# A change to a kernel

A Trainium2 kernel in Tile. Each change is traced through the code before it is run; then its result is given, and at the end why.

## The inputs

From the reference program:

~~~python
kernel_name = 'mk_adaln_ffn_d1_seqx_r2_e0f863'
~~~

The reference program's inputs, by name, type and shape:

~~~text
x: float32 [16, 512, 512]
itok_B_0_2: int32 [16]
L0_cond_W1: float32 [512, 128]
L0_cond_b1: float32 [128]
L0_cond_v: float32 [128]
L0_ffn_ln_gamma: float32 [512]
L0_ffn_ln_beta: float32 [512]
L0_ffn_fc1_q: int32 [512, 2048]
L0_ffn_fc1_scales: float32 [4, 2048]
L0_ffn_fc1_bias: float32 [2048]
L0_ffn_fc2_q: int32 [2048, 512]
L0_ffn_fc2_scales: float32 [16, 512]
L0_ffn_fc2_bias: float32 [512]
~~~

## The kernel

This version passes the check below.

~~~python
from contextlib import ExitStack
import concourse.bass as bass
import concourse.tile as tile
from concourse import mybir
from concourse.masks import make_identity
from concourse._compat import with_exitstack
F32 = mybir.dt.float32
F32R = mybir.dt.float32r
I32 = mybir.dt.int32
AF = mybir.ActivationFunctionType
ALU = mybir.AluOpType
AX = mybir.AxisListType
PSUM = bass.MemoryType.PSUM
DRAM = bass.MemoryType.DRAM
BIG = 1.0e30
EPS = 1.0e-5
P = 128
LAG = 16
BURST = (30, 32)
SLOTS = {
    "t0": -4, "t1": 0, "t2": 4, "t3": 6,
    "xf0": -3, "xf1": 1, "xf2": 5, "xf3": 7,
    "xTh0": -2, "xTh1": 2, "xTh2": 6, "xTh3": 8,
    "xTl0": 0, "xTl1": 4, "xTl2": 7, "xTl3": 9,
    "cp0": 9, "cp1": 10, "cp2": 11, "cp3": 12,
    "th": 13, "sp": 14, "ms": 14, "sr": 15, "sa": 16, "pm": 16, "sm": 18, "sd": 18, "pen": 19, "m1": 20, "m2": 22, "cc": 23, "mx": 24, "sc": 26, "dg": 28,
    "xh0": 19, "xh1": 24, "xh2": 27, "xh3": 30,
    "xl0": 19, "xl1": 24, "xl2": 27, "xl3": 30,
    "exp": 29, "e1": 31, "zp": 33, "zf": 34, "zs": 34, "dh": 33, "dl": 36, "cs": 35, "cl": 38, "vf": 39, "vs": 40, "zq": 40, "zc": 41, "rr": 41,
    "vp0": 35, "vp1": 36, "vp2": 37, "vp3": 38,
    "up0": 42, "up1": 44, "up2": 46, "up3": 48,
    "u0": 43, "u1": 45, "u2": 47, "u3": 49,
    "bn0": 44, "bn1": 46, "bn2": 48, "bn3": 50,
    "kk": 51, "k2": 53,
    "hn0": 53, "hn1": 53, "hn2": 54, "hn3": 54,
    "ht0": 56, "ht1": 58, "ht2": 62, "ht3": 66,
    "hf0": 57, "hf1": 59, "hf2": 63, "hf3": 67,
    "hh0": 58, "hh1": 61, "hh2": 64, "hh3": 68,
    "hl0": 60, "hl1": 64, "hl2": 66, "hl3": 69,
    "xb0": 66, "xb1": 67, "xb2": 70, "xb3": 71,
    "rs0": 70, "rs1": 72, "rs2": 74, "rs3": 76,
}
@with_exitstack
def pooled_ffn_kernel(ctx, tc, x, itok, w1c, b1c, vc, gamma, beta, q1, s1, b1, q2, s2, b2, out):
    nc = tc.nc
    NB, S, D = x.shape
    A = w1c.shape[1]
    F = q1.shape[1]
    NC = S // P
    ND = D // P
    NF = F // P
    assert A == P and S == 512 and D == 512
    const = ctx.enter_context(tc.tile_pool(name="const", bufs=1))
    wpool = ctx.enter_context(tc.tile_pool(name="weights", bufs=1))
    sb = ctx.enter_context(tc.tile_pool(name="work", bufs=1))
    ps = ctx.enter_context(tc.tile_pool(name="psum", bufs=1, space=PSUM))
    dr = ctx.enter_context(tc.tile_pool(name="scratch", bufs=1, space=DRAM))
    V = nc.vector
    G = nc.gpsimd
    AC = nc.scalar
    PE = nc.tensor
    def tmp(name, n=512, dt=F32):
        return sb.tile([P, n], dt, tag="tmp", bufs=6, name=name)
    def misc(name):
        return ps.tile([P, 512], F32, tag="misc", bufs=1, name=name)
    xt = {}
    def load_x(b):
        xt[b] = [sb.tile([P, D], F32, tag="x", bufs=12, name=f"x_{b}_{c}") for c in range(NC)]
        for c in range(NC):
            nc.sync.dma_start(out=xt[b][c], in_=x[b, c * P:(c + 1) * P, :])
    load_x(0)
    ident = const.tile([P, P], F32, name="ident")
    make_identity(nc, ident)
    NR1 = ND * NF
    rows = tmp("rows")[:, 0:P]
    r0 = {}
    at = 0
    for name, ap, n in (("gamma", gamma, ND), ("beta", beta, ND), ("b1", b1, NF), ("b1c", b1c, 1), ("v", vc, 1)):
        nc.scalar.dma_start(out=rows[at:at + n, :], in_=ap.rearrange("(r p) -> r p", p=P))
        r0[name] = at
        at += n
    nc.scalar.dma_start(out=rows[at:at + NR1, :], in_=s1.rearrange("g (c p) -> (g c) p", p=P))
    r0["s1"] = at
    at += NR1
    tp = misc("tp")
    PE.transpose(tp[:, 0:at], rows[0:at, :], ident[0:at, 0:at])
    cols = const.tile([P, at], F32, name="cols")
    V.tensor_copy(cols, tp[:, 0:at])
    def col(name, i=0, n=1):
        return cols[:, r0[name] + i:r0[name] + i + n]
    rat1 = const.tile([P, (ND - 1) * NF], F32, name="rat1")
    V.reciprocal(rat1, col("s1", NF, (ND - 1) * NF))
    V.tensor_tensor(rat1, rat1, col("s1", 0, (ND - 1) * NF), ALU.mult)
    w1cf = [tmp(f"w1cf{g}") for g in range(1)]
    w1f = w1cf[0]
    nc.scalar.dma_start(out=w1f.rearrange("p (k a) -> p k a", k=ND), in_=w1c.rearrange("(k p) a -> p k a", p=P))
    wch = const.tile([P, ND * A], F32R, name="wch")
    wcl = const.tile([P, ND * A], F32R, name="wcl")
    V.tensor_copy(wch, w1f)
    V.tensor_tensor(wcl, w1f, wch.bitcast(F32), ALU.subtract)
    vrep = const.tile([P, P], F32, name="vrep")
    V.tensor_scalar(vrep, ident, 0.0, col("v"), ALU.mult, ALU.add)
    onesf = const.tile([P, 2], F32, name="onesf")
    G.memset(onesf, 1.0)
    ones = const.tile([P, 2], F32R, name="ones")
    V.tensor_copy(ones, onesf)
    K = const.tile([P, P], F32, name="K")
    K2 = const.tile([P, P], F32, name="K2")
    G.iota(K, pattern=[[-1, P]], base=0, channel_multiplier=1, allow_small_or_imprecise_dtypes=True)
    V.tensor_scalar(K2, K, 0.0, None, ALU.is_lt)
    V.tensor_scalar(K, K, 0.0, None, ALU.is_gt)
    V.tensor_tensor(K, K, K2, ALU.subtract)
    V.tensor_tensor(K2, K, K, ALU.mult)
    pf = const.tile([P, 8], F32, name="pf")
    G.iota(pf[:, 0:1], pattern=[[0, 1]], base=0, channel_multiplier=1, allow_small_or_imprecise_dtypes=True)
    V.tensor_scalar(pf[:, 1:2], pf[:, 0:1], 32.0, None, ALU.is_ge)
    for t in (64.0, 96.0):
        V.tensor_scalar(pf[:, 2:3], pf[:, 0:1], t, None, ALU.is_ge)
        V.tensor_tensor(pf[:, 1:2], pf[:, 1:2], pf[:, 2:3], ALU.add)
    V.scalar_tensor_tensor(pf[:, 3:4], pf[:, 1:2], -32.0, pf[:, 0:1], ALU.mult, ALU.add)
    j4 = const.tile([P, NC], F32, name="j4")
    G.iota(j4, pattern=[[1, NC]], base=0, channel_multiplier=0, allow_small_or_imprecise_dtypes=True)
    sel = const.tile([P, NC], F32, name="sel")
    V.tensor_scalar(sel, j4, pf[:, 3:4], None, ALU.is_equal)
    Lm = const.tile([P, NC], F32, name="Lm")
    Um = const.tile([P, NC], F32, name="Um")
    Rm = const.tile([P, NC], F32, name="Rm")
    V.tensor_scalar(Lm, j4, pf[:, 3:4], None, ALU.is_gt)
    V.tensor_scalar(Um, j4, pf[:, 3:4], None, ALU.is_lt)
    V.tensor_scalar(pf[:, 4:5], pf[:, 3:4], float(NC), None, ALU.is_lt)
    V.tensor_scalar(Um, Um, pf[:, 4:5], None, ALU.mult)
    V.tensor_tensor(Rm, Lm, Um, ALU.add)
    V.tensor_scalar(Rm, Rm, -BIG, BIG, ALU.mult, ALU.add)
    iti = const.tile([P, NB], I32, name="iti")
    nc.scalar.dma_start(out=iti, in_=itok.rearrange("(o n) -> o n", o=1).to_broadcast((P, NB)))
    gt = const.tile([P, NB], F32, name="gt")
    V.tensor_copy(gt, iti)
    is0 = const.tile([P, NB], F32, name="is0")
    is1 = const.tile([P, NB], F32, name="is1")
    isc = const.tile([P, NB], F32, name="isc")
    V.tensor_scalar(is0, gt, 0.0, None, ALU.is_equal)
    V.tensor_scalar(is1, gt, 1.0, None, ALU.is_equal)
    V.tensor_tensor(isc, is0, is1, ALU.add)
    al = const.tile([P, NB], F32, name="al")
    be = const.tile([P, NB], F32, name="be")
    kd = const.tile([P, NB], F32, name="kd")
    V.tensor_copy(kd, isc)
    V.tensor_scalar(isc, isc, -1.0, 1.0, ALU.mult, ALU.add)
    V.scalar_tensor_tensor(al, kd, 0.5, isc, ALU.mult, ALU.subtract)
    V.tensor_tensor(be, is0, is1, ALU.subtract)
    nL = const.tile([P, NB], F32, name="nL")
    nU = const.tile([P, NB], F32, name="nU")
    nD = const.tile([P, NB], F32, name="nD")
    kL = const.tile([P, NB], F32, name="kL")
    kU = const.tile([P, NB], F32, name="kU")
    V.tensor_scalar(nL, is1, -BIG, None, ALU.mult)
    V.tensor_scalar(nU, is0, -BIG, None, ALU.mult)
    V.tensor_scalar(nD, isc, -BIG, None, ALU.mult)
    V.tensor_scalar(kL, is1, -1.0, 1.0, ALU.mult, ALU.add)
    V.tensor_scalar(kU, is0, -1.0, 1.0, ALU.mult, ALU.add)
    V.tensor_scalar(al, al, BIG, None, ALU.mult)
    V.tensor_scalar(be, be, 0.5 * BIG, None, ALU.mult)
    V.tensor_scalar(isc, isc, BIG, None, ALU.mult)
    jn = const.tile([P, NC], F32, name="jn")
    G.iota(jn, pattern=[[P, NC]], base=0, channel_multiplier=1, allow_small_or_imprecise_dtypes=True)
    jr = const.tile([P, NC], F32, name="jr")
    V.tensor_scalar(jr, jn, -1.0, float(S - 1), ALU.mult, ALU.add)
    cnt = const.tile([P, NB * NC], F32, name="cnt")
    penc = const.tile([P, NB * NC], F32, name="penc")
    scr = const.tile([P, NB * NC], F32, name="scr")
    bc = lambda t: t.rearrange("p (b o) -> p b o", o=1).to_broadcast((P, NB, NC))
    cb = lambda t: t.rearrange("p (o c) -> p o c", o=1).to_broadcast((P, NB, NC))
    v3 = lambda t: t.rearrange("p (b c) -> p b c", c=NC)
    V.tensor_tensor(v3(cnt), cb(jn), bc(kL), ALU.mult)
    V.tensor_tensor(v3(scr), cb(jr), bc(kU), ALU.mult)
    V.tensor_tensor(cnt, cnt, scr, ALU.add)
    V.tensor_tensor(v3(cnt), v3(cnt), bc(kd), ALU.add)
    V.tensor_tensor(v3(penc), cb(Lm), bc(nL), ALU.mult)
    V.tensor_tensor(v3(scr), cb(Um), bc(nU), ALU.mult)
    V.tensor_tensor(penc, penc, scr, ALU.add)
    V.tensor_tensor(v3(penc), v3(penc), cb(Rm), ALU.subtract)
    b2h = const.tile([P, D], F32, name="b2h")
    nc.scalar.dma_start(out=b2h, in_=b2.rearrange("(o n) -> o n", o=1).to_broadcast((P, D)))
    G.tensor_scalar(b2h, b2h, 0.5, 0.0, ALU.mult, ALU.add)
    mhalf = const.tile([P, NC], F32, name="mhalf")
    G.memset(mhalf, -0.5)
    e1 = const.tile([P, NC * P], F32R, name="e1")
    G.memset(e1.bitcast(F32), 0.0)
    rho = wpool.tile([P, NF, D], F32, name="rho")
    Q1 = [[wpool.tile([P, 512], F32R, name=f"q1_{g}_{n}") for n in range(F // 512)] for g in range(ND)]
    Q2 = [wpool.tile([P, D], F32R, name=f"q2_{f}") for f in range(NF)]
    hh, hl = {}, {}
    def prep(b, slots, misc, H):
        X = xt[b]
        T = {}
        todo = []
        when = {}
        def op(name, deps, fn):
            at = max([slots[name]] + [when[d] for d in deps])
            when[name] = at
            todo.append((at, len(todo), name, fn))
        c4 = lambda ap: ap.rearrange("p (c l) -> p c l", c=NC)
        blk = lambda ap, c: ap[:, c * P:(c + 1) * P]
        def high(dst, src, eng=None):
            eng = eng or H
            if eng is G:
                G.tensor_scalar(dst, src, 1.0, 0.0, ALU.mult, ALU.add)
            elif eng is V:
                V.tensor_copy(dst, src)
            else:
                AC.copy(dst, src)
        def low(dst, src, hi, eng=V):
            eng.tensor_tensor(dst, src, hi.bitcast(F32), ALU.subtract)
        def ftile(name, dt=F32R):
            T[name] = sb.tile([P, D], dt, tag="xs", bufs=8, name=f"{name}_{b}")
            return T[name]
        def t2(name, n=512):
            T[name] = tmp(f"{name}_{b}", n)
            return T[name]
        def small(name, n, dt=F32):
            T[name] = sb.tile([P, n], dt, tag=name, bufs=2, name=f"{name}_{b}")
            return T[name]
        def bank(name):
            T[name] = misc(f"{name}_{b}")
            return T[name]
        for d in range(ND):
            def f(d=d):
                t = bank(f"t{d}")
                for c in range(NC):
                    PE.transpose(blk(t, c), blk(X[c], d), ident)
            op(f"t{d}", (), f)
            op(f"xf{d}", (f"t{d}",), lambda d=d: AC.copy(t2(f"xf{d}"), T[f"t{d}"]))
            op(f"xTh{d}", (f"xf{d}",), lambda d=d: high(ftile(f"xTh{d}"), T[f"xf{d}"]))
            op(f"xTl{d}", (f"xTh{d}",), lambda d=d: low(ftile(f"xTl{d}"), T[f"xf{d}"], T[f"xTh{d}"]))
        for d in range(ND):
            def f(d=d):
                cp = T["cp"] if d else bank("cp")
                PE.matmul(cp, blk(wch, d), T[f"xTh{d}"], start=d == 0, stop=False)
                PE.matmul(cp, blk(wcl, d), T[f"xTh{d}"], start=False, stop=False)
                PE.matmul(cp, blk(wch, d), T[f"xTl{d}"], start=False, stop=d == ND - 1)
            op(f"cp{d}", (f"xTl{d}",) + ((f"cp{d - 1}",) if d else ()), f)
        op("th", ("cp3",), lambda: AC.activation(t2("th"), T["cp"], AF.Tanh, bias=col("b1c")))
        op("sp", ("th",), lambda: PE.matmul(bank("sp"), vrep, T["th"], start=True, stop=True))
        def f():
            G.memset(t2("pm", 513)[:, 0:1], -BIG)
            G.memset(t2("sm", 513)[:, 512:513], -BIG)
        op("ms", ("sp",), f)
        op("sr", ("sp",), lambda: AC.copy(t2("sr"), T["sp"]))
        op("sa", ("sr",), lambda: AC.activation(t2("sa"), T["sp"], AF.Identity, bias=nD[:, b:b + 1]))
        op("pm", ("sr", "ms"), lambda: V.tensor_tensor_scan(T["pm"][:, 1:513], T["sr"], T["sr"], -BIG, ALU.max, ALU.max))
        op("sm", ("sr", "ms"), lambda: V.tensor_tensor_scan(T["sm"][:, 0:512][:, ::-1], T["sr"][:, ::-1], T["sr"][:, ::-1], -BIG, ALU.max, ALU.max))
        op("sd", ("sr",), lambda: G.affine_select(c4(t2("sd")), c4(T["sr"]), pattern=[[0, NC], [-1, P]], compare_op=ALU.is_equal, fill=0.0, base=0, channel_multiplier=1))
        def f():
            pen = sb.tile([P, P], F32, tag="pen", bufs=1, name=f"pen_{b}")
            T["pen"] = pen
            V.tensor_scalar(pen, K2, al[:, b:b + 1], isc[:, b:b + 1], ALU.mult, ALU.add)
            V.scalar_tensor_tensor(pen, K, be[:, b:b + 1], pen, ALU.mult, ALU.add)
        op("pen", (), f)
        op("m1", ("pm", "sa"), lambda: V.scalar_tensor_tensor(T["sa"], T["pm"][:, 0:512], nL[:, b:b + 1], T["sa"], ALU.add, ALU.max))
        op("m2", ("sm", "m1"), lambda: V.scalar_tensor_tensor(T["sa"], T["sm"][:, 1:513], nU[:, b:b + 1], T["sa"], ALU.add, ALU.max))
        op("cc", ("m2",), lambda: G.tensor_tensor(c4(t2("cc")), c4(T["sa"]), penc[:, b * NC:(b + 1) * NC].rearrange("p (c o) -> p c o", o=1).to_broadcast((P, NC, P)), ALU.subtract))
        op("dg", ("m2", "pen"), lambda: V.tensor_tensor(c4(t2("dg")), c4(T["sa"]), T["pen"].rearrange("p (o l) -> p o l", o=1).to_broadcast((P, NC, P)), ALU.add))
        def f():
            mx = small("mx", 24)
            V.tensor_reduce(mx[:, 4:8], c4(T["sr"]), AX.X, ALU.max)
            V.tensor_tensor(mx[:, 16:20], mx[:, 4:8], sel, ALU.mult)
            V.tensor_reduce(mx[:, 20:21], mx[:, 16:20], AX.X, ALU.add)
        op("mx", ("sr",), f)
        def f():
            mx = T["mx"]
            V.tensor_reduce(mx[:, 0:4], c4(T["sd"]), AX.X, ALU.add)
            V.tensor_tensor(mx[:, 8:12], mx[:, 0:4], mx[:, 4:8], ALU.subtract)
        op("sc", ("sd", "mx"), f)
        for c in range(NC):
            op(f"xh{c}", (f"cp{c}",), lambda c=c: high(ftile(f"xh{c}"), X[c]))
            op(f"xl{c}", (f"xh{c}",), lambda c=c: low(ftile(f"xl{c}"), X[c], T[f"xh{c}"], G))
        def f():
            mx, cc, dg = T["mx"], T["cc"], T["dg"]
            AC.activation(mx[:, 12:16], mx[:, 8:12], AF.Exp)
            AC.activation(cc, cc, AF.Exp, bias=mx[:, 20:21], scale=-1.0)
            for c in range(NC):
                AC.activation(blk(dg, c), blk(dg, c), AF.Exp, bias=mx[:, c:c + 1], scale=-1.0)
        op("exp", ("sc", "cc", "dg"), f)
        e13 = lambda r: e1[:, r * 32:r * 32 + 3 * (P + 1) + 1:P + 1]
        def f():
            ex = T["mx"][:, 12:16]
            for r in range(3):
                V.tensor_copy(e13(r), ex)
            V.tensor_tensor(e13(3), ex, e13(0).bitcast(F32), ALU.subtract)
        op("e1", ("exp",), f)
        def f():
            zp = bank("zp")
            for c in range(NC):
                PE.matmul(zp[:, 0:2], blk(e1, c), ones, start=c == 0, stop=c == NC - 1)
        op("zp", ("e1",), f)
        op("zf", ("zp",), lambda: AC.copy(small("zf", 2), T["zp"][:, 0:2]))
        def f():
            zs, zf = small("zs", 2, F32R), T["zf"]
            V.tensor_copy(zs, zf)
            low(zs[64:96, :], zf[64:96, :], zs[64:96, :])
        op("zs", ("zf",), f)
        def one(name, dt=F32R):
            T[name] = sb.tile([P, S], dt, tag=name, bufs=1, name=f"{name}_{b}")
            return T[name]
        op("dh", ("exp",), lambda: high(one("dh"), T["dg"]))
        op("dl", ("dh",), lambda: low(one("dl"), T["dg"], T["dh"]))
        op("cs", ("exp",), lambda: high(one("cs"), T["cc"]))
        op("cl", ("cs",), lambda: low(T["cs"][32:64, :], T["cc"][32:64, :], T["cs"][32:64, :]))
        for c in range(NC):
            def f(c=c):
                vp = T["vp"] if c else bank("vp")
                PE.matmul(vp, blk(e1, c), T[f"xh{c}"], start=c == 0, stop=False)
                PE.matmul(vp, blk(e1, c), T[f"xl{c}"], start=False, stop=c == NC - 1)
            op(f"vp{c}", ("e1", f"xl{c}") + ((f"vp{c - 1}",) if c else ()), f)
        op("vf", ("vp3",), lambda: AC.copy(t2("vf"), T["vp"]))
        def f():
            vs, vf = one("vs"), T["vf"]
            high(vs, vf, V)
            low(vs[64:96, :], vf[64:96, :], vs[64:96, :])
        op("vs", ("vf",), f)
        def f():
            zq = bank("zq")
            for c in range(NC):
                z2 = zq[:, 2 * c:2 * c + 2]
                PE.matmul(z2, blk(T["dh"], c), ones, start=True, stop=False)
                PE.matmul(z2, blk(T["dl"], c), ones, start=False, stop=False)
                PE.matmul(z2, blk(T["cs"], c), T["zs"], start=False, stop=True)
        op("zq", ("dl", "cl", "zs"), f)
        op("zc", ("zq",), lambda: AC.copy(small("zc", 8), T["zq"][:, 0:8]))
        def f():
            sm4 = small("sm4", 12)
            V.tensor_tensor(sm4[:, 0:4], T["zc"][:, 0:8:2], cnt[:, b * NC:(b + 1) * NC], ALU.mult)
            V.reciprocal(sm4[:, 0:4], sm4[:, 0:4])
        op("rr", ("zc",), f)
        for c in range(NC):
            def f(c=c):
                up = bank(f"up{c}")
                PE.matmul(up, blk(T["dh"], c), T[f"xh{c}"], start=True, stop=False)
                PE.matmul(up, blk(T["dl"], c), T[f"xh{c}"], start=False, stop=False)
                PE.matmul(up, blk(T["dh"], c), T[f"xl{c}"], start=False, stop=False)
                PE.matmul(up, blk(T["cs"], c), T["vs"], start=False, stop=True)
            op(f"up{c}", ("dl", "cl", "vs", f"xl{c}"), f)
            op(f"u{c}", (f"up{c}",), lambda c=c: AC.copy(t2(f"u{c}"), T[f"up{c}"]))
            def f(c=c):
                mv = T["mv"] if c else small("mv", 2 * NC)
                bs = sb.tile([P, 6], F32, tag="bs", bufs=2, name=f"bs_{b}_{c}")
                V.bn_stats(bs, T[f"u{c}"])
                V.bn_aggr(mv[:, 2 * c:2 * c + 2], bs)
            op(f"bn{c}", (f"u{c}",) + ((f"bn{c - 1}",) if c else ()), f)
        def f():
            sm4 = T["sm4"]
            rr, r2, kk = sm4[:, 0:4], sm4[:, 4:8], sm4[:, 8:12]
            V.tensor_tensor(r2, rr, rr, ALU.mult)
            V.tensor_tensor(r2, r2, T["mv"][:, 1:8:2], ALU.mult)
            V.tensor_scalar(r2, r2, EPS, None, ALU.add)
            G.tensor_tensor(kk, r2, mhalf, ALU.pow)
        op("kk", ("rr", "bn3"), f)
        op("k2", ("kk",), lambda: V.tensor_tensor(T["sm4"][:, 8:12], T["sm4"][:, 8:12], T["sm4"][:, 0:4], ALU.mult))
        for c in range(NC):
            op(f"hn{c}", ("k2",), lambda c=c: V.tensor_scalar(ftile(f"hn{c}", F32), T[f"u{c}"], T["mv"][:, 2 * c:2 * c + 1], T["sm4"][:, 8 + c:9 + c], ALU.subtract, ALU.mult))
        hh[b], hl[b] = [None] * ND, [None] * ND
        for d in range(ND):
            def f(d=d):
                t = bank(f"ht{d}")
                for c in range(NC):
                    PE.transpose(blk(t, c), blk(T[f"hn{c}"], d), ident)
            op(f"ht{d}", ("hn0", "hn1", "hn2", "hn3"), f)
            op(f"hf{d}", (f"ht{d}",), lambda d=d: AC.activation(t2(f"hf{d}"), T[f"ht{d}"], AF.Identity, scale=col("gamma", d)))
            def f(d=d):
                hh[b][d] = sb.tile([P, S], F32R, tag="hh", bufs=5, name=f"hh_{b}_{d}")
                high(hh[b][d], T[f"hf{d}"])
            op(f"hh{d}", (f"hf{d}",), f)
            def f(d=d):
                hl[b][d] = sb.tile([P, S], F32R, tag="hl", bufs=5, name=f"hl_{b}_{d}")
                low(hl[b][d], T[f"hf{d}"], hh[b][d])
            op(f"hl{d}", (f"hh{d}",), f)
        for c in range(NC):
            op(f"xb{c}", (f"xl{c}",), lambda c=c: G.tensor_tensor(X[c], X[c], b2h, ALU.add))
            op(f"rs{c}", (f"xb{c}", f"u{c}", "rr"), lambda c=c: V.scalar_tensor_tensor(X[c], T[f"u{c}"], T["sm4"][:, c:c + 1], X[c], ALU.mult, ALU.add))
        return sorted(todo, key=lambda o: o[:2])
    ybank = {}
    yhl = {}
    zbank = {}
    def fc1_slot(t):
        g = (-t) % 4
        Fi = (t - 3 * g) // 4
        if Fi < 0 or Fi >= NB * NF:
            return
        b, f = divmod(Fi, NF)
        if g == 0:
            ybank[Fi] = ps.tile([P, S], F32, tag="y", bufs=3, name=f"yp_{Fi}")
        yp = ybank[Fi]
        w = Q1[g][f // 4][:, (f % 4) * P:(f % 4 + 1) * P]
        PE.matmul(yp, w, hh[b][g], start=g == 0, stop=False, skip_group_check=g > 0)
        PE.matmul(yp, w, hl[b][g], start=False, stop=True, skip_group_check=g > 0)
        if g < ND - 1:
            i = g * NF + f
            if BURST[0] <= t % 64 < BURST[1]:
                V.tensor_scalar(yp, yp, rat1[:, i:i + 1], None, ALU.mult)
            else:
                AC.activation(yp, yp, AF.Identity, scale=rat1[:, i:i + 1])
        else:
            y = sb.tile([P, S], F32, tag="yf", bufs=2, name=f"yf_{Fi}")
            yh = sb.tile([P, S], F32R, tag="yh", bufs=3, name=f"yh_{Fi}")
            yl = sb.tile([P, S], F32R, tag="yl", bufs=3, name=f"yl_{Fi}")
            AC.activation(y, yp, AF.Silu, scale=col("s1", (ND - 1) * NF + f), bias=bias1[:, f:f + 1])
            G.tensor_scalar(yh, y, 1.0, 0.0, ALU.mult, ALU.add)
            G.tensor_tensor(yl, y, yh.bitcast(F32), ALU.subtract)
            yhl[Fi] = (yh, yl)
            del ybank[Fi]
    def fc2_slot(t):
        Fi, tt = divmod(t - LAG, 4)
        if Fi < 0 or Fi >= NB * NF:
            return
        b, f = divmod(Fi, NF)
        if f == 0 and tt % 2 == 0:
            zbank[tt // 2] = ps.tile([P, 2, D], F32, tag=f"z{tt // 2}", bufs=1, name=f"z_{Fi}_{tt}")
        z = zbank[tt // 2]
        yh, yl = yhl[Fi]
        w = slice(tt * P, (tt + 1) * P)
        PE.matmul(z[:, tt % 2, :], yh[:, w], Q2[f], start=f == 0, stop=False, skip_group_check=f > 0)
        PE.matmul(z[:, tt % 2, :], yl[:, w], Q2[f], start=False, stop=True, skip_group_check=f > 0)
        if tt % 2:
            if f < NF - 1:
                V.tensor_tensor(z, z, rho[:, f:f + 1, :].to_broadcast((P, 2, D)), ALU.mult)
            else:
                for i in range(2):
                    c = tt - 1 + i
                    zt = tmp(f"zt_{b}_{c}")
                    V.tensor_tensor(zt, z[:, i, :], rho[:, NF - 1, :], ALU.mult)
                    (G if i else V).tensor_tensor(xt[b][c], xt[b][c], zt, ALU.add)
                    nc.sync.dma_start(out=out[b, c * P:(c + 1) * P, :], in_=xt[b][c])
    def step(gen, until):
        if gen[0] is None:
            return
        while gen[1] <= until:
            try:
                gen[1] = next(gen[0])
            except StopIteration:
                gen[0] = None
                return
    NPN = 512 // P
    NN = F // 512
    bh = const.tile([P, 2 * ND], F32R, name="bh")
    bh2 = bh.rearrange("p (g t) -> p g t", t=2)
    V.tensor_copy(bh2[:, :, 0], col("beta", 0, ND))
    V.tensor_tensor(bh2[:, :, 1], col("beta", 0, ND), bh2[:, :, 0].bitcast(F32), ALU.subtract)
    bias1 = const.tile([P, NF], F32, name="bias1")
    stage = {}
    def load_weights(n):
        for key, src in [((1, g, n), q1[g * P:(g + 1) * P, n * 512:(n + 1) * 512]) for g in range(ND)] + \
                [((2, f), q2[f * P:(f + 1) * P, :]) for f in range(n * NPN, (n + 1) * NPN)]:
            stage[key] = sb.tile([P, 512], I32, tag="x", bufs=12, name="st")
            nc.sync.dma_start(out=stage[key], in_=src)
    def convert(eng, *key):
        dst = Q1[key[1]][key[2]] if key[0] == 1 else Q2[key[1]]
        if eng is V:
            V.tensor_scalar(dst, stage[key], -128.0, None, ALU.add)
        else:
            G.tensor_scalar(dst, stage[key], 1.0, -128.0, ALU.mult, ALU.add)
    def beta_products(n, bank):
        bp = bank(f"bp{n}")
        for f in range(NPN):
            for g in range(ND):
                i = f * ND + g
                PE.matmul(bp[:, 2 * i:2 * i + 2], Q1[g][n][:, f * P:(f + 1) * P], bh[:, 2 * g:2 * g + 2], start=True, stop=True)
        return bp
    def beta_bias(n, bp):
        lo, hi = n * NPN, (n + 1) * NPN
        bq = sb.tile([P, NPN * ND], F32, tag="bq", bufs=1, name="bq")
        V.tensor_reduce(bq, bp[:, 0:2 * NPN * ND].rearrange("p (i t) -> p i t", t=2), AX.X, ALU.add)
        b3 = bq.rearrange("p (f g) -> p f g", g=ND)
        V.tensor_tensor(b3, b3, col("s1", 0, ND * NF).rearrange("p (g f) -> p f g", g=ND)[:, lo:hi, :], ALU.mult)
        V.tensor_reduce(bias1[:, lo:hi], b3, AX.X, ALU.add)
        V.tensor_tensor(bias1[:, lo:hi], bias1[:, lo:hi], col("b1", lo, NPN), ALU.add)
    W = NF * D // P
    flat = s2.rearrange("g (q w) -> (g q) w", w=W)
    sn = const.tile([P, W], F32, name="sn")
    sd = const.tile([P, W], F32, name="sd")
    G.memset(sd, 2.0)
    nc.scalar.dma_start(out=sn, in_=flat)
    nc.scalar.dma_start(out=sd[0:P - P // NF, :], in_=flat[P // NF:P, :])
    ra = sb.tile([P, D], F32, tag="hl", bufs=5, name="ra")
    rh = sb.tile([P, D], F32R, tag="vs", bufs=1, name="rh")
    rl = sb.tile([P, D], F32R, tag="hh", bufs=5, name="rl")
    G.memset(ra, 0.0)
    idr = const.tile([P, NF], F32R, name="idr")
    V.tensor_copy(idr, ident[:, 0:NF])
    V.reciprocal(sd, sd)
    V.tensor_tensor(sn, sn, sd, ALU.mult)
    nc.scalar.dma_start(out=ra[0:NF, :], in_=sn)
    def ratios():
        V.tensor_copy(rh, ra)
        V.tensor_tensor(rl, ra, rh.bitcast(F32), ALU.subtract)
    def spread(f):
        t = ps.tile([P, 2, D], F32, tag=f"z{f // 2 % 2}", bufs=1, name=f"rho{f}")
        for i in range(2):
            one = idr[:, f + i:f + i + 1].to_broadcast((P, P))
            PE.matmul(t[:, i, :], one, rh, start=True, stop=False)
            PE.matmul(t[:, i, :], one, rl, start=False, stop=True)
        AC.copy(rho[:, f:f + 2, :], t)
    turn = [0]
    def anybank(name):
        turn[0] += 1
        tag, n = (("misc", 1), ("y", 3), ("y", 3), ("y", 3))[turn[0] % 4]
        return ps.tile([P, 512], F32, tag=tag, bufs=n, name=name)
    queue = []
    def later(at, fn):
        queue.append((at, len(queue), fn))
    with tc.manual_schedule():
        load_weights(0)
        if NB > 1:
            load_x(1)
        for n in range(1, NN):
            load_weights(n)
        for g in range(ND):
            convert(G, 1, g, 0)
        hooks = {
            "xTl3": [ratios] + [lambda f=f: convert(V, 2, f) for f in range(NPN)] + [lambda g=g: convert(V, 1, g, 1) for g in range(ND)] + [lambda f=f: convert(V, 2, f) for f in range(NPN, 2 * NPN)],
            "cp3": [lambda: bps.append(beta_products(0, anybank)), lambda: spread(0), lambda: spread(2)],
            "sa": [lambda f=f: spread(f) for f in range(4, NF, 2)],
            "dg": [lambda: beta_bias(0, bps[0])],
        }
        bps = []
        for _, k, name, fn in prep(0, dict.fromkeys(SLOTS, 0), anybank, AC):
            if name[:2] in ("xb", "rs"):
                later(SLOTS[name] - 64, fn)
            else:
                fn()
                for h in hooks.get(name, ()):
                    h()
        for n in range(1, NN):
            at = (3, 18, 30)[n - 1]
            if n > 1:
                for i in range(ND):
                    later(at - 12 + 2 * i, lambda i=i, n=n: convert((V, G)[i % 2], 1, i, n))
                    later(at - 4 + 2 * i, lambda i=i, n=n: convert((V, G)[i % 2], 2, n * NPN + i))
            later(at, lambda n=n: bps.append(beta_products(n, misc)))
            later(at + 1, lambda n=n: beta_bias(n, bps[n]))
        first = min(SLOTS.values())
        for t in range(first, NB * 64 + LAG):
            i = t % 64
            if i == LAG + 10 and t // 64 + 2 < NB:
                load_x(t // 64 + 2)
            nb, r = divmod(t - first, 64)
            if r == 0:
                if nb + 1 < NB:
                    for at, k, _, fn in prep(nb + 1, SLOTS, misc, G):
                        later(at + nb * 64, fn)
                queue.sort(key=lambda o: o[0])
            fc1_slot(t)
            fc2_slot(t)
            while queue and queue[0][0] <= t:
                queue.pop(0)[2]()
_INS = ['x', 'itok_B_0_2', 'L0_cond_W1', 'L0_cond_b1', 'L0_cond_v', 'L0_ffn_ln_gamma', 'L0_ffn_ln_beta', 'L0_ffn_fc1_q', 'L0_ffn_fc1_scales', 'L0_ffn_fc1_bias', 'L0_ffn_fc2_q', 'L0_ffn_fc2_scales', 'L0_ffn_fc2_bias']
def build(arrays):
    import concourse.bacc as _bacc
    nc = _bacc.Bacc("TRN2", target_bir_lowering=False, num_devices=1)
    args = []
    for name in _INS:
        a = arrays[f"in_{name}_dram"]
        args.append(nc.dram_tensor(f"in_{name}_dram", a.shape, mybir.dt.from_np(a.dtype), kind="ExternalInput").ap())
    args.append(nc.dram_tensor("out_0_dram", arrays["in_x_dram"].shape, F32, kind="ExternalOutput").ap())
    with tile.TileContext(nc) as tc:
        pooled_ffn_kernel(tc, *args)
    return nc
def kernel(**inputs):
    import numpy as _np
    from concourse.bass_utils import run_bass_kernel_spmd as _run
    arrays = {f"in_{name}_dram": _np.ascontiguousarray(inputs[name]) for name in _INS}
    nc = build(arrays)
    r = _run(nc, [arrays], core_ids=[0])
    return r.results[0]["out_0_dram"]
~~~

## The check

Each version is built for the chip and then run in the instruction-level simulator with its race detector on. The run must end, and the outputs must be finite and agree with the reference within bounds. A version can fail by a data race, a semaphore race, a deadlock, NaN or inf, wrong values, a read of memory that it has not written, or a refusal by the build. The simulator fills memory that was never written with NaN and refuses most reads of bytes that still belong to an earlier tile. Tile gives a tile its slot at its first write; tiles of one tag take their slots in the order in which the code first writes them, while other ready work may be reordered; a deadlock over slots is found when the kernel is built.

## Change 1, to the kernel above

~~~diff
--- before.py
+++ after.py
@@ -212,7 +212,8 @@
         def low(dst, src, hi, eng=V):
             eng.tensor_tensor(dst, src, hi.bitcast(F32), ALU.subtract)
         def ftile(name, dt=F32R):
-            T[name] = sb.tile([P, D], dt, tag="xs", bufs=8, name=f"{name}_{b}")
+            tag, n = ("hh" if name[1] == "h" else "hl", 5) if b == 0 and name[0] == "x" and name[1] != "T" else ("xs", 8)
+            T[name] = sb.tile([P, D], dt, tag=tag, bufs=n, name=f"{name}_{b}")
             return T[name]
         def t2(name, n=512):
             T[name] = tmp(f"{name}_{b}", n)
@@ -258,7 +259,7 @@
         op("pen", (), f)
         op("m1", ("pm", "sa"), lambda: V.scalar_tensor_tensor(T["sa"], T["pm"][:, 0:512], nL[:, b:b + 1], T["sa"], ALU.add, ALU.max))
         op("m2", ("sm", "m1"), lambda: V.scalar_tensor_tensor(T["sa"], T["sm"][:, 1:513], nU[:, b:b + 1], T["sa"], ALU.add, ALU.max))
-        op("cc", ("m2",), lambda: G.tensor_tensor(c4(t2("cc")), c4(T["sa"]), penc[:, b * NC:(b + 1) * NC].rearrange("p (c o) -> p c o", o=1).to_broadcast((P, NC, P)), ALU.subtract))
+        op("cc", ("m2",), lambda: (V if b == 0 else G).tensor_tensor(c4(t2("cc")), c4(T["sa"]), penc[:, b * NC:(b + 1) * NC].rearrange("p (c o) -> p c o", o=1).to_broadcast((P, NC, P)), ALU.subtract))
         op("dg", ("m2", "pen"), lambda: V.tensor_tensor(c4(t2("dg")), c4(T["sa"]), T["pen"].rearrange("p (o l) -> p o l", o=1).to_broadcast((P, NC, P)), ALU.add))
         def f():
             mx = small("mx", 24)
@@ -272,7 +273,7 @@
             V.tensor_tensor(mx[:, 8:12], mx[:, 0:4], mx[:, 4:8], ALU.subtract)
         op("sc", ("sd", "mx"), f)
         for c in range(NC):
-            op(f"xh{c}", (f"cp{c}",), lambda c=c: high(ftile(f"xh{c}"), X[c]))
+            op(f"xh{c}", (f"cp{c}",) if b else (), lambda c=c: high(ftile(f"xh{c}"), X[c]))
             op(f"xl{c}", (f"xh{c}",), lambda c=c: low(ftile(f"xl{c}"), X[c], T[f"xh{c}"], G))
         def f():
             mx, cc, dg = T["mx"], T["cc"], T["dg"]
@@ -368,7 +369,7 @@
             op(f"hf{d}", (f"ht{d}",), lambda d=d: AC.activation(t2(f"hf{d}"), T[f"ht{d}"], AF.Identity, scale=col("gamma", d)))
             def f(d=d):
                 hh[b][d] = sb.tile([P, S], F32R, tag="hh", bufs=5, name=f"hh_{b}_{d}")
-                high(hh[b][d], T[f"hf{d}"])
+                high(hh[b][d], T[f"hf{d}"], G)
             op(f"hh{d}", (f"hf{d}",), f)
             def f(d=d):
                 hl[b][d] = sb.tile([P, S], F32R, tag="hl", bufs=5, name=f"hl_{b}_{d}")
@@ -480,9 +481,9 @@
     G.memset(sd, 2.0)
     nc.scalar.dma_start(out=sn, in_=flat)
     nc.scalar.dma_start(out=sd[0:P - P // NF, :], in_=flat[P // NF:P, :])
-    ra = sb.tile([P, D], F32, tag="hl", bufs=5, name="ra")
-    rh = sb.tile([P, D], F32R, tag="vs", bufs=1, name="rh")
-    rl = sb.tile([P, D], F32R, tag="hh", bufs=5, name="rl")
+    ra = sb.tile([P, D], F32, tag="yf", bufs=2, name="ra")
+    rh = sb.tile([P, D], F32R, tag="yh", bufs=3, name="rh")
+    rl = sb.tile([P, D], F32R, tag="yl", bufs=3, name="rl")
     G.memset(ra, 0.0)
     idr = const.tile([P, NF], F32R, name="idr")
     V.tensor_copy(idr, ident[:, 0:NF])
@@ -517,12 +518,14 @@
             convert(G, 1, g, 0)
         hooks = {
             "xTl3": [ratios] + [lambda f=f: convert(V, 2, f) for f in range(NPN)] + [lambda g=g: convert(V, 1, g, 1) for g in range(ND)] + [lambda f=f: convert(V, 2, f) for f in range(NPN, 2 * NPN)],
-            "cp3": [lambda: bps.append(beta_products(0, anybank)), lambda: spread(0), lambda: spread(2)],
-            "sa": [lambda f=f: spread(f) for f in range(4, NF, 2)],
+            "cp3": [lambda: bps.append(beta_products(0, anybank))],
+            "sa": [lambda f=f: spread(f) for f in range(0, 8, 2)],
+            "vf": [lambda f=f: spread(f) for f in range(8, 12, 2)],
+            "u3": [lambda f=f: spread(f) for f in range(12, 16, 2)],
             "dg": [lambda: beta_bias(0, bps[0])],
         }
         bps = []
-        for _, k, name, fn in prep(0, dict.fromkeys(SLOTS, 0), anybank, AC):
+        for _, k, name, fn in prep(0, dict(SLOTS, **{f"x{h}{c}": 8 for h in "hl" for c in range(NC)}), anybank, AC):
             if name[:2] in ("xb", "rs"):
                 later(SLOTS[name] - 64, fn)
             else:
~~~

### Trace

1. The diff, hunk by hunk.
   - `ftile`: for batch 0, xh0-3 go to tag "hh" (5 slots) and xl0-3 to tag "hl" (5 slots). All others stay in "xs".
   - `cc`: for batch 0, on V instead of G.
   - `xh{c}`: for batch 0, no dependence on `cp{c}`.
   - `hh{d}`: `high` is forced to G.
   - ra, rh, rl: tags yf(2), yh(3), yl(3) instead of hl, vs, hh.
   - Hooks: the spreads are split over "sa", "vf" and "u3".
   - The prologue's prep runs with SLOTS, with xh and xl at 8, instead of all zeros.

2. Tag expression. It parses as `(("hh" or "hl"), 5) if b == 0 and x-not-T else ("xs", 8)`. "xh0" gives "hh", "xl0" gives "hl", "xTh0" has name[1] = "T" and gives "xs", and "hn0" has name[0] = "h" and gives "xs". Every tile of these tags is [P, 512] of 4-byte elements, with bufs equal to the tag's other uses. No pool grows.

3. New emission order. `op` takes the maximum of its slot and its dependencies' slots. Every dependency is defined earlier in the code, so ties sort the producer first.
   - The list runs t0 -4, xf0 -3, xTh0 -2, t1 0, xTl0 0, xf1 1, xTh1 2, t2 4, xTl1 4, xf2 5, t3 6, xTh2 6, xf3 7, xTl2 7, then xTh3, xh and xl at 8.
   - Then xTl3 and cp0 at 9, cp3 at 12, th 13, sp and ms 14, sr 15, sa and pm 16, sm and sd 18, pen 19, m1 20, m2 22, cc 23, mx 24, sc 26, dg 28, exp 29, e1 31.
   - At slot 9, xTl3 has the lower index and precedes cp0, so cp3's reads of xTl3 find it written.
   - T names used without a listed dependency: `sc` reads T["mx"] (24 before 26), `exp` reads T["mx"], and `rs` reads T["sm4"], made by `rr` at 41. `hn` reads T["u{c}"] and T["mv"], which precede slot 53. No key is missing.

4. Can xh0 run before X is there? It reads X[c], written by `nc.sync.dma_start` in `load_x(0)`. The cp0 dependence only placed it in the list; Tile tracks the read after the DMA write. xh is on AC and xl on G behind four converts, whose stage loads were issued before the loads that wait for slots. This closes.

5. Tags hh and hl: do the four x tiles outlive the need? "hh" holds xh0-3. Their last readers are vp3 (38) and up3 (48). hh_0_0 is written at 58, after all of those in program order. It takes the fifth slot, and hh_0_1 to hh_0_3 take released ones. The same holds for hl: xl's readers are vp and up, and hl_0_0 comes at 60. The later `xb` lists xl only as a position and reads X and b2h. No first write waits for a later reader.

6. Tag xs, 8 slots. Batch 0 now writes xTh0-3 and xTl0-3 (8), then hn0-3 at 53 and 54, with the eight released by cp3. Batch 1's xTh0 comes in the main loop, and hn's last reader, ht3, is in the prologue. Closed.

7. Tag tmp, 6 slots, under the new order.
   - xf0-3: each is freed by its xTl; at most two or three are live.
   - th, pm, sm, sr, sa, sd: six first writes. th ends at sp before pm begins, so five are live at sd.
   - cc at 23: pm ended at m1 and sm at m2, so sr, sa, sd and cc are live. dg at 28 adds one, with sr and sd ended at mx and sc.
   - vf at 39: dg ended at dl (36) and cc at cl (38). u0-3 follow at 43 to 49.
   - u0-3 stay until `rs` in the main loop, leaving two. hf0 57, hf1 59, hl0 60 frees hf0, hf2 63 takes it, hl1 64 frees hf1, hl2 66 frees hf2, hf3 67 fits.
   - Peak is six at 63 and never seven. Main loop: xf0_1 at -3 and xf1_1 at 1 (xTl0 at 0), xf2_1 at 5 (xTl1 at 4), with rs0 at 6. No cycle over slots.

8. PSUM through `anybank`. The turns are t0 y, t1 y, t2 y, t3 misc, cp y, bp0 y, sp y, zp misc, vp y, zq y, up0 y, up1 misc, up2 y, up3 y, ht0 y, ht1 misc, ht2 y, ht3 y.
   - The risk is bp0, held from cp3's hook to dg's hook: does another tile need its slot? Only sp is allocated between, and y has three slots (cp, bp0, sp). beta_bias(0) comes at 28, before zp at 33. `bps` has its entry by then.
   - zp (misc) is read at zf 34 before up1 at 44; vp is read at vf 39 and zq at zc 41 before up2 at 46 needs a slot.

9. Spreads: is every row of rho written before fc2 reads it? range(0,8,2) gives 0, 2, 4, 6; range(8,12,2) gives 8, 10; range(12,16,2) gives 12, 14. With NF = 16 (64 slots a batch, 4 each) all rows 0-15 are covered. Names "sa", "vf" and "u3" all occur and none starts with "xb" or "rs", so every hook runs. z0 and z1 alternate, each freed by `AC.copy(rho...)`; fc2 takes them first at t = 16, behind all spreads.

10. ra, rh, rl. ra's memset and DMA come before `ratios`, which is hooked on xTl3 at 9, while the first spread comes after sa at 16. rh and rl are last read by spread(14) after u3 at 49. yf, yh and yl see their first y tile in `fc1_slot` at g = 3, t = 9 for Fi = 0, later on all queues. The "vs" tag now holds only vs_0. Tile tracks the release.

11. Engines. `cc` on V takes SBUF fp32 operands starting at partition 0, with a broadcast input as `dg` has; legal. `high(..., G)` writes SBUF F32R from SBUF hf. G never touches PSUM there: hf is made by AC from ht. The Trainium skill's PSUM page bars GpSimd only from PSUM operands. The DVE and GpSimd port sharing on the SBUF page is an exclusive lock that costs time and leaves the bytes alone.

12. Staging tag "x", 12 slots. x_0 (4) and stage 0 (8) fill it; x_1 waits for the four G converts. The stage-1 Q1 loads wait for the Q2 converts in xTl3's hook, and so on. Ahead of those converts on V stand only the xTl ops and `ratios`. These need x_0, the setup constants, and ra's DMA on the scalar queue, none behind the blocked sync loads. No loop.

13. Weighing. The numerics are unchanged, since only order, engine and slots move. The riskiest new access is hh_0_1-3 and hl_0_1-3 landing on slots of xh and xl. It is closed by `up3` at 48, the last reader, standing before `hh0` at 58. The tmp peak of exactly six at hf2 is closed by `hl0` at 60. The forecast is that the check is passed.

Verdict before the run: it passes the check (chance of passing: 91 in 100).

### Result

The version passed the check.

## Why change 1 passed

A near version deadlocked:

~~~text
DeadlockException: Deadlock detected!
Tile st_289 (needed by I-290, InstDMACopy from kernel.py::455) is waiting for a slot of tag 'x' of pool 'work' (bufs=12); all of that tag's slots are held by st_281, st_283, st_285, st_287, x_0_0_69, x_0_1_70, x_0_2_71, x_0_3_72, x_1_0_257, x_1_1_258, x_1_2_259, x_1_3_260.
Tile vs_0_531 (needed by I-532, InstTensorCopy from kernel.py::209) is waiting for a slot of tag 'vs' of pool 'work' (bufs=1); all of that tag's slots are held by rh_231.
If the tiles on a line above must be live at the same time, raise bufs= for their tag or give some of them another tag.
  line 574, in kernel: nc = build(arrays)
  line 567, in build: with tile.TileContext(nc) as tc:
~~~

From that version to this one:

~~~diff
--- before.py
+++ after.py
@@ -482,7 +482,7 @@
     nc.scalar.dma_start(out=sn, in_=flat)
     nc.scalar.dma_start(out=sd[0:P - P // NF, :], in_=flat[P // NF:P, :])
-    ra = sb.tile([P, D], F32, tag="hl", bufs=5, name="ra")
-    rh = sb.tile([P, D], F32R, tag="vs", bufs=1, name="rh")
-    rl = sb.tile([P, D], F32R, tag="hh", bufs=5, name="rl")
+    ra = sb.tile([P, D], F32, tag="yf", bufs=2, name="ra")
+    rh = sb.tile([P, D], F32R, tag="yh", bufs=3, name="rh")
+    rl = sb.tile([P, D], F32R, tag="yl", bufs=3, name="rl")
     G.memset(ra, 0.0)
     idr = const.tile([P, NF], F32R, name="idr")
~~~

The easiest break was the life of `rh`. The `"u3"` hook runs `spread(12)` and `spread(14)`, which still read `rh`, while `vs_0` is first written at `vs` (40). The near version put `rh` in `tag="vs", bufs=1`. There `vs_0` waits for the slot, `up0` to `up3` read `T["vs"]`, `u3` reads up3's bank, and the spreads that would release `rh` stand after `u3` on the PE and AC queues under `tc.manual_schedule()`. The message says this: `vs_0_531` waits for tag 'vs', held by `rh_231`. The `st_289` line is likely a consequence: its tag's slots are held by x tiles and later weight stages whose releases come in the main loop, never reached.

`rh = sb.tile([P, D], F32R, tag="yh", bufs=3, name="rh")` closes it. The first `yh` of `fc1_slot` comes at t = 9 of the main loop, behind `spread(14)`, and `vs_0` finds its tag free. `ra` and `rl` move likewise to `yf` and `yl`, whose first tiles come equally late. The rule, from code and message: under `tc.manual_schedule()`, in a one-slot tag, the last reader of the old tile must not stand behind work that needs the new one.

On a chip. No chip run of this version is shown, and a pass in the simulator leaves that open.

The trace in hindsight. The forecast was right. Step 10 decided it: it places the last read of `rh` after `u3` and frees "vs", but does not draw the `vs`, `up3`, `u3`, spread cycle, and step 13 ranks other accesses first.

False:
- Step 3, "t1 0, xTl0 0": `xTl0` has the lower index, so it precedes `t1`; likewise `xTl1` before `t2`, `xTh2` before `t3`, `xTl2` before `xf3`.
- Step 3, "T names used without a listed dependency": `sc` lists `"mx"`, `exp` lists `"sc"`, which lists `"mx"`, and `rs` lists `"rr"`, which makes `sm4`.
- Step 7, "at most two or three are live", is loose rather than false: in code order one `xf` is live.
- Step 7, "Peak is six at 63": six are already live at `hf1`, 59.
- Step 10, "now holds only vs_0": the tag holds one `vs` tile per batch.

The pass settles the tmp and PSUM slot doubts in the build.

To carry over. When reads of a setup tile are moved later in a manually scheduled prologue, find the next tile of its tag that needs its slot (in a one-slot tag, the next tile) and check that nothing it feeds must finish before those reads.
